# A change to a kernel

A Trainium2 kernel in raw Bass. Each change is traced through the code before it is run; then its result is given, and at the end why.

## The inputs

The reference program's inputs, by name, type and shape:

~~~text
x: float32 [4, 512, 256]
ctx_1024: float32 [4, 512, 256]
mask_SxS2_bk1: bool [512, 512]
L0_xattn_Wq: float32 [256, 256]
L0_xattn_bq: float32 [256]
L0_xattn_Wk: float32 [256, 256]
L0_xattn_bk: float32 [256]
L0_xattn_Wv: float32 [256, 256]
L0_xattn_bv: float32 [256]
L0_xattn_Wo: float32 [256, 256]
L0_xattn_bo: float32 [256]
L0_ffn_W1: float32 [8, 256, 1024]
L0_ffn_b1: float32 [8, 1024]
L0_ffn_W2: float32 [8, 1024, 256]
L0_ffn_b2: float32 [8, 256]
L0_ffn_Wr: float32 [256, 8]
L0_ffn_br: float32 [8]
L1_xattn_wq_w: float32 [256, 1024]
L1_xattn_wq_b: float32 [1024]
L1_xattn_wk_w: float32 [256, 1024]
L1_xattn_wk_b: float32 [1024]
L1_xattn_wv_w: float32 [256, 1024]
L1_xattn_wv_b: float32 [1024]
L1_xattn_mk: float32 [1, 128, 1024]
L1_xattn_mv: float32 [1, 128, 1024]
L1_xattn_wo_w: float32 [1024, 256]
L1_xattn_wo_b: float32 [256]
L1_ffn_qweights: int32 [6, 256, 256]
L1_ffn_scales: float32 [6, 256, 16]
L1_ffn_biases: float32 [6, 256]
L1_ffn_lora_a: float32 [6, 32, 256]
L1_ffn_lora_b: float32 [6, 256, 32]
L1_ffn_ln_gamma: float32 [3, 256]
L1_ffn_ln_beta: float32 [3, 256]
~~~

## The kernel

This version passes the check below. Parts that the changes do not touch are left out, as marked.

~~~python
from contextlib import ExitStack
import concourse.bass as bass
from concourse import mybir
F32 = mybir.dt.float32
F32R = mybir.dt.float32r
BF16 = mybir.dt.bfloat16
I32 = mybir.dt.int32
U32 = mybir.dt.uint32
U8 = mybir.dt.uint8
ALU = mybir.AluOpType
ACT = mybir.ActivationFunctionType
AX = mybir.AxisListType.X
P = 128
B, S, D = 4, 512, 256
NT = S // P
DC = D // P
N_TILES = B * NT
# ... lines 18 to 25 left out
H1, DK = 16, 64
MEM = P
PAIRS = H1 // 2
KT1 = NT + 1
# ... lines 30 to 40 stand in the diff
    def at(self, b, n):
        assert isinstance(b, int) or self.first * self.per + self.before + n > 0
        return b * self.per + (self.before + n)
    def wait(self, eng, b, n):
        at = self.at(b, n)
        if not isinstance(at, int) or at > 0:
            eng.wait_ge(self.sem, at)
    def wait_apart(self, eng, b, n, met, at):
        value = self.at(b, n)
        if not isinstance(value, int):
            value = eng.to_reg(value)
        eng.wait_ge(met, at)
        eng.wait_ge(self.sem, value)
def attention0(nc, x_all, A, held):
    with ExitStack() as ctx:
        def sb(name, shape, dt=F32):
            return ctx.enter_context(nc.sbuf_tensor("a0_" + name, shape, dt))
        def ps(name, shape, dt=F32):
            return ctx.enter_context(nc.psum_tensor("a0_" + name, shape, dt))
        def sem(name):
            return ctx.enter_context(nc.semaphore("a0_" + name))
        M_BANKS = 3
# ... lines 63 to 68 left out
        ident = sb("ident", [P, P])
# ... lines 70 to 90 left out
        probs = sb("probs", [P, 4, 2, S])
# ... lines 92 to 95 left out
        o_norm = sb("o_norm", [P, NG0, S])
        p_s = ps("p_s", [P, 2, 2, S])
        p_m = ps("p_m", [P, M_BANKS, S])
# ... lines 99 to 157 left out
        def _(sp):
# ... lines 159 to 171 left out
            def stack(b, half):
                at = 8 * (half % 2)
                for n, (stack, parts) in enumerate(halves):
                    split_ready.wait(sp, b, 2 * half + n + 1)
                    for k, part in enumerate(parts):
                        sp.dma_start(stack[DH0 * k:DH0 * (k + 1), at:at + G0, :].bitcast(F32),
                                     part[0:P // 2, n, :].bitcast(F32)).then_inc(stacked[0].sem, 16)
            def stack_last(half):
                at = 8 * (half % 2) + G0
                for n, (stack, parts) in enumerate(halves):
                    for k, part in enumerate(parts):
                        sp.dma_start(stack[DH0 * k:DH0 * (k + 1), at:at + G0, :].bitcast(F32),
                                     part[P // 2:P, n, :].bitcast(F32)).then_inc(stacked[1].sem, 16)
            def bring_maxima(b, g):
                nm_ready.wait(sp, b, g + 1)
                at = G0 * (g % NG0)
# ... lines 188 to 209 left out
        def _(pool):
# ... lines 211 to 226 left out
            def bias(b):
# ... lines 228 to 238 left out
        def _(act):
# ... lines 240 to 244 left out
            def project(b, half, n, m):
                split_ready.wait(act, b, 2 * half + n - 1)
                for count in stacked:
                    count.wait(act, b, 16 * 6 * half)
                at = half % 2
# ... lines 250 to 253 left out
            def exps(b, g, j):
# ... lines 255 to 257 left out
                act.activation(probs[:, j % 4, :, :], p_s[:, j % 2, :, :], ACT.Exp).then_inc(exp_done.sem, 1)
            def read_output(b, g):
                pv_done.wait(act, b, NT * (g + 1))
                act.activation(o_norm[:, g, :], p_o[:], ACT.Copy).then_inc(o_read.sem, 1)
# ... lines 262 to 291 left out
        def _(dve):
            bv_slots = bv[:].rearrange("p (h s) -> p h s", s=SLOT)
            def begin_norm(b):
# ... lines 295 to 303 left out
                dve.tensor_scalar(rstd[:], mean_var[:, :, 1], EPS, None, ALU.add).then_inc(stats_done.sem, 1)
# ... lines 305 to 317 left out
            def values(b, fill, i):
                m = fill.bank()
                m_full.wait(dve, b, fill.n)
                dve.tensor_tensor(v[:, 2 * i:2 * i + 2, :, 0:DH0], m.rearrange("p (t h d) -> p t h d", t=2, h=H0),
                                  bv_slots[:, :, 0:DH0].unsqueeze(1).broadcast_to([P, 2, H0, DH0]),
                                  ALU.add).then_inc(m_free.sem, 1)
            def split(b, half, n):
                hi_ready.wait(dve, b, 2 * half + n + 1)
                if n == 0:
                    for count in stacked:
                        count.wait(dve, b, 16 * 6 * half)
# ... lines 329 to 340 left out
            def normalize(b, fill, freed, g):
# ... lines 342 to 347 left out
                dve.tensor_tensor(o_norm[:, g, :], o_norm[:, g, :], recip[:], ALU.mult).then_inc(norm_ready.sem, 1)
# ... lines 349 to 420 left out
        def _(pe):
            class Banks(Fill):
# ... lines 423 to 425 left out
                def free(self, count=m_free, n=None):
                    if len(self.readers) >= M_BANKS:
                        before, at = self.readers[-M_BANKS]
                        before.wait(pe, self.b, at)
# ... lines 430 to 443 left out
            def project(b, banks, half, n):
# ... lines 445 to 451 left out
                at = P * (half % 2)
# ... lines 453 to 556 left out
            with pe.Fori(0, B - 1) as b:
                turn(b, True)
            turn(B - 1, False)
class Attention1Weights:
# ... lines 561 to 563 left out
    def __init__(self, nc, ctx):
        def sb(name, shape):
            return ctx.enter_context(nc.sbuf_tensor("a1_" + name, shape, F32))
        each, lins = DC * self.HD, NLIN * DC * D
        space = sb("space", [P, 3 * each])
        assert 3 * each == 2 * lins
# ... lines 570 to 577 left out
        self.stats = sb("row_stats", [P, N_TILES, 6])
        self.mean_var = sb("row_mean_var", [P, N_TILES, 2])
        self.rstd = sb("row_rstd", [P, N_TILES])
        self.ffn_in = ctx.enter_context(nc.semaphore("a1_ffn_in"))
        self.bqk = sb("bqk", [P, 2, PAIRS])
        self.loaded = ctx.enter_context(nc.semaphore("a1_weights_in"))
# ... lines 584 to 592 left out
def mixture_attention1(nc, x_all, A, held):
    with ExitStack() as ctx:
        def sb(name, shape, dt=F32):
            return ctx.enter_context(nc.sbuf_tensor("a1_" + name, shape, dt))
        def ps(name, shape, dt=F32):
            return ctx.enter_context(nc.psum_tensor("a1_" + name, shape, dt))
# ... lines 599 to 606 stand in the diff
        BRING, RANK = 3, 2
        QUERY_PARTS, KEY_PARTS = 3, 5
        assert PAIRS % HELD == 0
        wq, wk, wv, bv, bo, bqk = held.wq, held.wk, held.wv, held.bv, held.bo, held.bqk
        with ExitStack() as until_experts_end:
            w1, w2 = (until_experts_end.enter_context(nc.sbuf_tensor("a1_" + name, shape, F32))
                      for name, shape in (("w1", [P, RING, DC, FF]), ("w2", [P, RING, FC, D])))
# ... lines 614 to 617 left out
        probs = sb("probs", [P, KT1, 2, S])
        back = probs[:, 0:NT].rearrange("p k i (t d) -> p (k i t) d", d=D)
        xn_all = back
        o_norm = sb("o_norm", [P, PAIRS, S])
        e_xn_t = o_norm[:, 0:4].rearrange("p (u c) n -> p u c n", u=2)
        zeros = o_norm[:, 4:7].rearrange("p a n -> p (a n)")
        xn = o_norm[:, PAIRS - 2:PAIRS, :].rearrange("p a (t d) -> p (a t) d", d=D)
        v = sb("v", [P, 2, NT, 2 * P])
# ... lines 626 to 647 stand in the diff
        br = sb("br", [P, E])
        ident = sb("ident", [P, P])
        ones = sb("ones", [P, P])
        minus_half = sb("minus_half", [P, NT])
        e_stats, e_mean_var, e_rstd = held.stats, held.mean_var, held.rstd
        top = sb("top", [P, N_TILES])
        e_total = sb("e_total", [P, N_TILES])
        chosen = sb("chosen", [P, N_TILES])
        ends = sb("ends", [P, 2, 2 * E])
        first = sb("first", [P, E])
        slot_f = sb("slot_f", [P, N_TILES])
        owner_f = sb("owner_f", [P, TILES])
        b1 = sb("b1", [P, RING, FC])
# ... lines 661 to 673 left out
        neg_max = sb("neg_max", [2 * NT, P], F32R)
        recip = sb("recip", [P, S])
        p_s = ps("p_s", [P, 2, 2, S])
        M_BANKS = 3
# ... lines 678 to 702 stand in the diff
                 ("out", "score", "score", "maximum", "maximum", "maximum", "times_v", "value"),
                 ("out", "score", "score", "maximum", "maximum", "maximum", "times_v", "value"),
                 ("out", "score", "score", "maximum", "maximum", "times_v", "rows"),
                 ("out", "score", "maximum", "maximum", "total", "score", "turn", "times_v"))
        ROW_FILLS = 2
        PER_MAX = 2 * (NT + 1)
        def steps(p, kt, ahead, behind):
            for what in STEPS[kt]:
                if what == "value" and (p % 2 or p == PAIRS - 2 and not ahead):
                    continue
                if what == "rows" and (p != PAIRS - 4 or not ahead):
# ... lines 714 to 722 left out
        FILLS = {"query": 1, "key": 1, "maximum": 1, "turn": 1, "value": 1, "rows": ROW_FILLS, "out": 1, "total": 1}
        DVE_FILLS = {"maximum": 1, "value": 1, "rows": ROW_FILLS, "out": 1, "total": 1}
# ... lines 725 to 732 left out
        assert PER % M_BANKS == 0
# ... lines 734 to 756 left out
        OPENING = (("key", 0), ("values", 0), ("key", 1), ("values", 1), ("key", 2), ("rows", 0), ("query", 0), ("query", 1),
                   ("maxima", 0), ("query", 2), ("maxima", 1))
        OPENING_FILLS = {"values": 1, "rows": ROW_FILLS, "maxima": PER_MAX + 1}
# ... lines 760 to 765 left out
        class Fill:
            def __init__(self, start=0):
                self.n = start
            def bank(self):
                self.n += 1
                return p_m[:, (BASE + self.n - 1) % M_BANKS, :]
# ... lines 772 to 774 left out
        def _(sp):
            sp.dma_start(wr[:], A["L0_wr"]).then_inc(e_loaded, 16)
            sp.dma_start(br[:], A["L0_br"].partition_broadcast(P)).then_inc(e_loaded, 16)
            for dst, src in ((xn_t[:].rearrange("p c n -> p (c n)"), A["L1_mk"]), (mem_v[:], A["L1_mv"])):
# ... lines 779 to 807 stand in the diff
                                 (hi[0:P:2], hi[1:P:2], lo[0:P:2], lo[1:P:2])):
# ... lines 809 to 819 stand in the diff
                                 part[:, n, :].bitcast(F32)).then_inc(landed, 16)
            def stack_key(p, n, landed):
                s = 2 * (p % HELD)
                for dst, part in zip(key_halves(k_hl, lambda half, i: half[:, s + i, :]),
                                     (hi[0:P:2], hi[1:P:2], lo[0:P:2], lo[1:P:2])):
                    sp.dma_start(dst.bitcast(F32), part[:, n, :].bitcast(F32)).then_inc(landed, 16)
# ... lines 826 to 852 left out
                stack_key(p, KEY_AT[p], k_first[p])
            for p in range(BRING):
                split_ready.wait(sp, -1, 2 * PAIRS + BRING + p + 1)
# ... lines 856 to 862 stand in the diff
                turn(b, True)
            turn(B - 1, False)
        @block.gpsimd
        def _(pool):
            pool.memset(zeros[:], 0.0).then_inc(e_filled, 1)
            pool.memset(ident[:], 0.0)
# ... lines 869 to 875 left out
            pool.affine_select(out=ident[:], in_=ident[:], compare_op=ALU.not_equal, fill=1.0, base=0,
# ... lines 877 to 885 left out
            pool.iota(expert_id[:], pattern=[[0, N_TILES], [1, E]], base=-E, channel_multiplier=0,
                      allow_small_or_imprecise_dtypes=True)
            pool.iota(steps_of[:], pattern=[[0, E], [CT, STEPS_OF]], base=0, channel_multiplier=0,
                      allow_small_or_imprecise_dtypes=True)
            pool.iota(tile_id[:], pattern=[[1, TILES], [0, E]], base=0, channel_multiplier=0,
                      allow_small_or_imprecise_dtypes=True).then_inc(e_consts, 1)
            pool.wait_ge(cleared, 16 * ZERO_PARTS)
            pool.wait_ge(slots_ready, 1)
            for t in range(N_TILES):
                pool.indirect_dma_start(out=A["x_slots"], out_offset=bass.IndirectOffsetOnAxis(ap=slot[:, t:t + 1], axis=0),
# ... lines 896 to 906 stand in the diff
            def bias(b):
                xn_ready.wait(pool, b, 1 + 1)
                xb = x_all[:, bass.ds((b + 1) * NT, NT), :]
                pool.tensor_tensor(xb, xb, bo[:].unsqueeze(1).broadcast_to([P, NT, D]), ALU.add)\
                    .then_inc(biased.sem, 1)
            def add_tile(b, p, kt):
# ... lines 913 to 915 left out
                pool.tensor_tensor(probs[:, kt], probs[:, kt - 1], probs[:, kt], ALU.add)\
                    .then_inc(tile_added.sem, 1)
            def turn(b, ahead):
                for p in range(PAIRS):
                    if ahead and p == PAIRS - 5:
                        invert_deviation(b)
                    if not ahead and p == PAIRS - 1:
                        pool.wait_ge(f_stats_done, 3)
                        r = e_rstd[:, 0:N_TILES - NT].rearrange("p (u t) -> p u t", t=NT)
                        pool.tensor_tensor(r, r, minus_half[:].unsqueeze(1).broadcast_to([P, B - 1, NT]), ALU.pow)
                    for kt in range(1, KT1):
                        add_tile(b, p, kt)
# ... lines 928 to 934 stand in the diff
                pool.indirect_dma_start(out=back[:, t, :], out_offset=None, in_=A["y_slots"],
                                        in_offset=bass.IndirectOffsetOnAxis(ap=slot[:, t:t + 1], axis=0))\
                    .then_inc(gathered[t // NT], 16)
            bias(-1)
            turn(0, True)
            with pool.Fori(1, B - 1) as b:
# ... lines 941 to 943 left out
        def _(act):
            for u in range(B):
                act.wait_ge(e_turned_rows, u + 1)
                if u >= 2:
                    act.wait_ge(l_full, u - 1)
                for c in range(DC):
                    last = act.activation(e_xn_t[:, u % 2, c, :], p_h[:, 2 * (u % 2) + c, :], ACT.Copy)
# ... lines 951 to 968 stand in the diff
                if isinstance(b, int) and b == 0 and p == BRING:
                    for landed in q_first:
                        act.wait_ge(landed, 16 * QUERY_PARTS)
                    for landed in k_first:
                        act.wait_ge(landed, 16 * KEY_PARTS)
                act.activation(hi[:, n, :], m, ACT.Identity, bias=bqk[:, n, p % PAIRS:p % PAIRS + 1])\
                   .then_inc(hi_ready.sem, 1)
            def exps(b, p, kt, total):
# ... lines 977 to 981 left out
                act.activation(probs[:, kt, :, :], p_s[:, (KT1 * p + kt) % 2, :, :], ACT.Exp).then_inc(exp_done.sem, 1)
            def read_output(b, p):
                pv_done.wait(act, b, KT1 * (p + 1))
                norm_ready.wait(act, b, p - 1)
                act.activation(o_raw[:, p % 2, :], p_o[:], ACT.Copy).then_inc(o_read.sem, 1)
# ... lines 987 to 1010 left out
            def open_project(n, p, at, freed):
# ... lines 1012 to 1015 left out
                act.activation(hi[:, at, :], m, ACT.Identity, bias=bqk[:, n, p:p + 1]).then_inc(hi_ready.sem, 1)
# ... lines 1017 to 1033 left out
        def _(dve):
            def measure(u):
# ... lines 1036 to 1043 left out
                dve.tensor_scalar(e_rstd[:, NT * u:NT * (u + 1)], e_mean_var[:, NT * u:NT * (u + 1), 1], EPS, None,
                                  ALU.add).then_inc(e_stats_done, 1)
# ... lines 1046 to 1066 left out
            step(dve.tensor_tensor(logits[:], p_l[:], br[:].unsqueeze(1).broadcast_to([P, N_TILES, E]), ALU.add))
# ... lines 1068 to 1075 left out
            step(dve.tensor_reduce(e_total[:], e_exps[:], AX, ALU.add))
            dve.reciprocal(gate[:], e_total[:])
            dve.wait_ge(ranked, 1)
            step(dve.tensor_copy(upto[:, 0, N_TILES:, :], p_rank_sum.rearrange("p (t e) -> p t e", e=E)))
            for k in range(4):
                was, now = upto[:, k % 2], upto[:, (k + 1) % 2]
                step(dve.tensor_tensor(now[:, N_TILES:, :], was[:, N_TILES:, :],
                                       was[:, N_TILES - (1 << k):2 * N_TILES - (1 << k), :], ALU.add))
            counts = upto[:, 0, 2 * N_TILES - 1, :]
            step(dve.tensor_tensor(over[:], counts.unsqueeze(2).broadcast_to([P, E, STEPS_OF]), steps_of[:], ALU.is_gt))
            step(dve.tensor_reduce(ends[:, 0, E:], over[:], AX, ALU.add))
            for k in range(3):
                was, now = ends[:, k % 2], ends[:, (k + 1) % 2]
                step(dve.tensor_tensor(now[:, E:], was[:, E:], was[:, E - (1 << k):2 * E - (1 << k)], ALU.add))
            step(dve.tensor_scalar(first[:], ends[:, 1, E - 1:2 * E - 1], float(CT), None, ALU.mult))
            step(dve.tensor_tensor(place[:], upto[:, 0, N_TILES - 1:2 * N_TILES - 1, :],
                                   first[:].unsqueeze(1).broadcast_to([P, N_TILES, E]), ALU.add))
            step(dve.tensor_tensor(place[:], p_rank.rearrange("p (t e) -> p t e", e=E), place[:], ALU.add))
            step(dve.tensor_tensor(place[:], place[:], one_hot[:], ALU.mult))
            step(dve.tensor_reduce(slot_f[:], place[:], AX, ALU.add))
            dve.tensor_copy(slot[:], slot_f[:]).then_inc(slots_ready, 1)
            step(dve.tensor_tensor(past[:], tile_id[:], ends[:, 1, E:].unsqueeze(1).broadcast_to([P, TILES, E]),
                                   ALU.is_ge))
            step(dve.tensor_reduce(owner_f[:], past[:], AX, ALU.add))
            dve.tensor_scalar(owner[:], owner_f[:], float(E - 1), None, ALU.min).then_inc(owner_ready, 1)
            dve.wait_ge(held.loaded, held.LOADS)
            dve.wait_ge(loaded, 16 * 2)
            flat = lambda t: t[:].rearrange("p c n -> p (c n)")
            dve.tensor_scalar(bqk[:, 0, :], bqk[:, 0, :], DK ** -0.5, None, ALU.mult).then_inc(bqk_ready, 1)
            dve.tensor_scalar(wq[:], wq[:], DK ** -0.5, None, ALU.mult).then_inc(scaled, 1)
# ... lines 1106 to 1120 stand in the diff
                    dve.scalar_tensor_tensor(out=x_all[:, t, :], in0=back[:, t, :], scalar=gate[:, t:t + 1],
                                             in1=x_all[:, t, :], op0=ALU.mult, op1=ALU.add).then_inc(combined, 1)
            def begin_norm(b):
                xb = x_all[:, bass.ds((b + 1) * NT, NT), :]
# ... lines 1125 to 1132 left out
                dve.tensor_scalar(rstd[:], mean_var[:, :, 1], EPS, None, ALU.add).then_inc(stats_done.sem, 1)
            def end_norm(b):
                xb = x_all[:, bass.ds((b + 1) * NT, NT), :]
# ... lines 1136 to 1147 left out
            def values(b, fill, group, half):
# ... lines 1149 to 1151 left out
                dve.tensor_tensor(v[:, group % 2, 2 * half:2 * half + 2, :], m.rearrange("p (t d) -> p t d", t=2),
                                  cols.unsqueeze(1).broadcast_to([P, 2, 2 * P]), ALU.add).then_inc(m_free.sem, 1)
# ... lines 1154 to 1185 left out
            def normalize(b, p, m, n, freed):
# ... lines 1187 to 1191 left out
                dve.tensor_tensor(o_norm[:, p % PAIRS, :], o_raw[:, p % 2, :], recip[:], ALU.mult).then_inc(norm_ready.sem, 1)
            def add_output(b, fill, t, back):
# ... lines 1194 to 1198 left out
                dve.tensor_tensor(xb[:, t, :], xb[:, t, :], m[:, 0:D], ALU.add).then_inc(m_free.sem, 1)
            def measure_ahead(b):
# ... lines 1201 to 1209 left out
                dve.tensor_scalar(e_rstd[:, 0:N_TILES - NT], e_mean_var[:, 0:N_TILES - NT, 1], EPS, None,
                                  ALU.add).then_inc(f_stats_done, 1)
# ... lines 1212 to 1220 left out
            def add_lora(b, fill, lin):
# ... lines 1222 to 1225 left out
                dve.tensor_tensor(w, w, m.rearrange("p (c d) -> p c d", c=DC), ALU.add).then_inc(m_free.sem, 1)
# ... lines 1227 to 1286 left out
            for what, p in OPENING:
# ... lines 1288 to 1297 left out
                elif what == "query":
# ... lines 1299 to 1301 left out
                    elif p == 1:
                        combine(2)
                        combine(3)
                        dve.wait_ge(combined, N_TILES)
# ... lines 1306 to 1311 left out
            with dve.Fori(1, B - 1) as b:
# ... lines 1313 to 1315 left out
        def _(pe):
            def turn_tokens(u):
# ... lines 1318 to 1320 left out
                for t in range(NT):
                    for c in range(DC):
                        mm = pe.transpose(p_h[:, 2 * (u % 2) + c, P * t:P * (t + 1)],
                                          xn_all[:, NT * u + t, P * c:P * (c + 1)], ident[:])
# ... lines 1325 to 1337 left out
                    turn_tokens(u + 1)
                score_rows(u)
            pe.wait_ge(hot_ready, 1)
            hot = one_hot[:].rearrange("p t e -> p (t e)")
# ... lines 1342 to 1375 stand in the diff
                    self.b, self.freed, self.readers = b, freed, list(readers)
                def free(self, count=m_free, n=None):
                    if len(self.readers) >= M_BANKS:
                        before, at = self.readers[-M_BANKS]
                        before.wait(pe, self.b, at)
# ... lines 1381 to 1387 left out
            def turn_rows(b, banks):
                xn_ready.wait(pe, b, 1 + 1)
                each = NT // ROW_FILLS
                for i in range(ROW_FILLS):
                    m = banks.free()
                    for c in range(DC):
                        for k in range(each):
                            mm = pe.transpose(m[:, (c * each + k) * P:(c * each + k + 1) * P],
                                              xn[:, each * i + k, c * P:(c + 1) * P], ident[:])
                    done(mm)
            def project(b, banks, p, n):
# ... lines 1399 to 1405 left out
                at = P * (p % PAIRS)
                for c in range(DC):
                    mm = pe.matmul(m, w[:, c, at:at + P], src[:, c, :], start=(c == 0), stop=(c == DC - 1))
                done(mm)
            def values(b, banks, group, half):
                m = banks.free()
                at = 2 * P * (group % 4)
                for i in range(2):
                    t = 2 * half + i
# ... lines 1415 to 1418 left out
            def maximum(b, banks, p, i, first=None):
                head, t = i % 2, i // 2
                s = 2 * (p % HELD) + head
                rows = slice(DK * head, DK * (head + 1))
# ... lines 1423 to 1485 left out
            def lora(banks, lin):
                m = banks.free()
                rows = slice(LR * (lin // 2), LR * (lin // 2 + 1))
# ... lines 1489 to 1584 left out
def feed_forward1(nc, x_all, A, held):
    with ExitStack() as ctx:
        def sb(name, shape, dt=F32):
            return ctx.enter_context(nc.sbuf_tensor("f1_" + name, shape, dt))
        def ps(name, shape, dt=F32):
            return ctx.enter_context(nc.psum_tensor("f1_" + name, shape, dt))
        def sem(name):
            return ctx.enter_context(nc.semaphore("f1_" + name))
        BLOCKS = NLIN // 2
        w = held.scale
        bias = sb("bias", [P, NLIN, D])
        gamma, beta = sb("gamma", [P, BLOCKS, DC]), sb("beta", [P, BLOCKS, DC])
        ident = sb("ident", [P, P])
# ... lines 1598 to 1604 left out
        p_t = ps("p_t", [P, 2, DC, S])
        p_y = ps("p_y", [P, 2, NT, D])
# ... lines 1607 to 1614 left out
        cleared, consts, loaded = sem("cleared"), sem("consts"), sem("loaded")
        stats_done, rstd_ready = sem("stats_done"), sem("rstd_ready")
        h_ready, y_ready = sem("h_ready"), sem("y_ready")
# ... lines 1618 to 1623 left out
        def _(sp):
            sp.dma_start(bias[:].rearrange("p l d -> p (l d)"), A["f1_bias"].partition_broadcast(P)).then_inc(loaded, 16)
# ... lines 1626 to 1633 left out
        def _(pool):
            pool.memset(ident[:], 0.0)
            pool.memset(minus_half[:], -0.5).then_inc(cleared, 1)
            pool.wait_ge(cleared, 1)
# ... lines 1638 to 1642 left out
            def add_bias(blk, u):
                pool.wait_ge(t_full, step_at(blk, 0, u) + 1)
                pool.tensor_tensor(h[:, u], h[:, u], bias[:, 2 * blk + 1, :].unsqueeze(1).broadcast_to([P, NT, D]),
                                   ALU.add).then_inc(biased, 1)
            invert_deviation(-1, B - 1)
            pool.wait_ge(loaded, LOADS)
            for blk, u in RUNS:
                add_bias(blk, u)
                invert_deviation(blk, u)
                if blk == BLOCKS - 1:
                    pool.wait_ge(biased, B * blk + u + 1)
                    xu = x_all[:, u * NT:(u + 1) * NT, :]
                    pool.tensor_tensor(xu, xu, h[:, u], ALU.add).then_inc(joined, 1)
        @block.scalar
        def _(act):
            act.wait_ge(loaded, LOADS)
            for k, (blk, second, u) in enumerate(STEPS):
                act.wait_ge(t_full, k + 1)
                for c in range(DC):
                    if second:
                        last = act.activation(y_t[:, u, c, :], p_t[:, k % 2, c, :], ACT.Gelu,
                                              bias=beta[:, blk, c:c + 1], scale=gamma[:, blk, c:c + 1])
# ... lines 1665 to 1668 left out
        def _(dve):
            def measure(blk, u, src):
# ... lines 1671 to 1679 left out
                dve.tensor_scalar(rstd[:, u, :], mean_var[:, u, :, 1], EPS, None, ALU.add).then_inc(stats_done, 1)
# ... lines 1681 to 1694 left out
            def begin(k, blk, u):
                dve.wait_ge(lin_full, k + 1)
                dve.tensor_tensor(y[:, u], p_y[:, k % 2], bias[:, 2 * blk, :].unsqueeze(1).broadcast_to([P, NT, D]),
                                  ALU.add).then_inc(lin_read, 1)
                dve.wait_ge(lin_read, k + 1)
                measure(blk, u, y[:, u])
            def end(k, blk, u):
# ... lines 1702 to 1708 left out
                dve.tensor_tensor(into, p_y[:, k % 2], into, ALU.add).then_inc(lin_read, 1)
# ... lines 1710 to 1716 left out
        def _(pe):
            pe.wait_ge(consts, 1)
            def turn(k):
                blk, second, u = STEPS[k]
                src = (h, y)[second]
                if second:
                    pe.wait_ge(y_ready, B * blk + u + 1)
                elif blk == 0:
                    pe.wait_ge(h_ready, u + 1)
# ... lines 1726 to 1756 left out
def lay_out(inputs):
    import numpy as np
    a = {k: np.asarray(v) for k, v in inputs.items()}
    def rows(w):
# ... lines 1761 to 1765 left out
    turned = lambda w: w.reshape(-1, 4, 4, DH0).transpose(0, 1, 3, 2).reshape(-1, D)
# ... lines 1767 to 1812 left out
    A = {k: nc.dram_tensor("in_" + k, v.shape, U8 if v.dtype == bool else mybir.dt.from_np(v.dtype),
                              kind="ExternalInput").ap()
         for k, v in arrays.items()}
    A["out"] = nc.dram_tensor("out", [B, S, D], F32, kind="ExternalOutput").ap()
    for name in ("x_slots", "y_slots"):
        A[name] = nc.dram_tensor(name, [TILES * CT, D], F32, kind="Internal").ap()
# ... lines 1819 to 1827 left out
~~~

## The check

Each version is built for the chip and then run in the instruction-level simulator with its race detector on. The run must end, and the outputs must be finite and agree with the reference within bounds. A version can fail by a data race, a semaphore race, a deadlock, NaN or inf, wrong values, a read of memory that it has not written, or a refusal by the build. The simulator fills memory that was never written with NaN and refuses most reads of bytes that still belong to an earlier tile. The race detector takes semaphore waits and drains, with what follows from them, as order. Queue order serves between TensorE's matmuls and transposes, except in the row-tile case below; on another engine it does not order a compute instruction's write after an earlier compute instruction's read, whatever the distance. It also counts as data races, when nothing orders them, two engines on one PSUM bank and 32-partition quadrant, reads included; two matmuls from different row tiles of one tiling mode into one bank and quadrant; and two Pool instructions in which different Q7 cores both read or both write the same 16 partitions, the cores being counted from each operand's start partition. A wait on an engine's compute instruction covers its earlier compute instructions. Most reads of SBUF or PSUM bytes last written under another tensor's name are refused, padding included.

## Change 1, to the kernel above

~~~diff
--- before.py
+++ after.py
@@ -30,11 +30,9 @@
 NLIN, LR, GROUP = 6, 32, 16
 E, FF = 8, 1024
 FC = FF // P
-CT = 256
-TT = CT // P
+CT = P
 TILES = B * S // CT + E - 1
 RING = 3
-assert TILES % RING == 0
 class Count:
     def __init__(self, sem, per, before=0, first=0):
         self.sem, self.per, self.before, self.first = sem, per, before, first
@@ -599,8 +597,9 @@
         def sem(name):
             return ctx.enter_context(nc.semaphore("a1_" + name))
         STEPS_OF = B * S // CT
-        TURNS = TILES // RING
-        ZERO_PARTS = 5
+        HALVES = FF // S
+        ZERO_ROWS = 6 * P
+        ZERO_PARTS = -(-TILES * CT // ZERO_ROWS)
         HD = H1 * DK
         ROWS = DK + 1
         HELD = 4
@@ -626,22 +625,22 @@
         scrap = sb("o_raw", [P, 2, S])
         o_raw = scrap
         v_rows = v[:].rearrange("p g t d -> p (g t d)")
-        e_rows = v_rows[:, 0:RING * TT * D].rearrange("p (r t d) -> p r t d", r=RING, t=TT)
-        rows_t = o_raw[:].rearrange("p a (c n) -> p a c n", c=DC)
+        e_rows = v_rows[:, 0:RING * D].rearrange("p (r d) -> p r d", r=RING)
+        rows_t = o_raw[:, :, 0:DC * CT].rearrange("p a (c n) -> p a c n", c=DC)
         small = o_raw[:].rearrange("p a n -> p (a n)")
         before = small[:, 0:P]
         expert_id, one_hot, logits, shifted, e_exps = (
             small[:, P * i:P * (i + 1)].rearrange("p (t e) -> p t e", e=E) for i in range(1, 6))
-        tile_id, past = (small[:, P * i:P * i + TILES * E].rearrange("p (t e) -> p t e", e=E) for i in range(6, 8))
-        hidden = probs[:, NT].rearrange("p i (c n) -> p (i c) n", n=CT)
+        tile_id, past = (small[:, P * i:P * i + TILES * E].rearrange("p (t e) -> p t e", e=E) for i in (6, 3))
+        h_rows = o_norm[:, 0:4].rearrange("p (b a) n -> p b (a n)", b=2)
+        hidden = o_norm[:, 4:8].rearrange("p (b a) (c n) -> p b (a c) n", b=2, n=CT)
         small_2 = probs[:, NT].rearrange("p i n -> p (i n)")
         upto = small_2[:, 0:4 * N_TILES * E].rearrange("p (k t e) -> p k t e", k=2, e=E)
         place = small_2[:, 4 * N_TILES * E:5 * N_TILES * E].rearrange("p (t e) -> p t e", e=E)
         over, steps_of = (small_2[:, at:at + E * STEPS_OF].rearrange("p (e k) -> p e k", e=E)
                           for at in (5 * N_TILES * E, 5 * N_TILES * E + E * STEPS_OF))
-        yb = sb("yb", [P, RING * (TT + 1) * D])
-        y = yb[:, 0:RING * TT * D].rearrange("p (r t d) -> p r t d", r=RING, t=TT)
-        b2 = yb[:, RING * TT * D:RING * (TT + 1) * D].rearrange("p (r d) -> p r d", r=RING)
+        yb = sb("yb", [P, PAIRS * D])
+        y, b2 = (yb[:, RING * D * i:RING * D * (i + 1)].rearrange("p (r d) -> p r d", r=RING) for i in range(2))
         wo = yb[:, 0:PAIRS * D].rearrange("p (a d) -> p a d", d=D)
         slot, gate, owner = sb("slot", [P, N_TILES], U32), sb("gate", [P, N_TILES]), sb("owner", [P, TILES], I32)
         wr = sb("wr", [P, DC, E])
@@ -678,25 +677,21 @@
         p_mo = ps("p_mo", [P, M_BANKS + 1, S])
         p_m, p_o = p_mo[:, 0:M_BANKS, :], p_mo[:, M_BANKS, :]
         p_h = p_s[:].rearrange("p a i n -> p (a i) n")
-        p_y = p_mo[:, M_BANKS - 1:M_BANKS + 1, :]
-        p_t = p_m[:, 0, :].rearrange("p (c n) -> p c n", c=DC)
+        p_y = p_mo[:, 3, 0:D]
+        p_t = p_mo[:, 0, 0:DC * CT].rearrange("p (c n) -> p c n", c=DC)
+        p_ht = p_mo[:, 1:3, :].rearrange("p a (c n) -> p (a c) n", n=CT)
         p_l = p_m[:, 1, 0:N_TILES * E].rearrange("p (t e) -> p t e", e=E)
-        p_rank, p_rank_sum = p_y[:, 0, 0:N_TILES * E], p_y[:, 1, 0:N_TILES * E]
+        p_rank, p_rank_sum = p_mo[:, 2, 0:N_TILES * E], p_mo[:, 3, 0:N_TILES * E]
         cleared, e_filled, e_consts, e_loaded = sem("cleared"), sem("e_filled"), sem("e_consts"), sem("e_loaded")
         e_stats_done, e_rstd_ready, e_xn_ready = sem("e_stats_done"), sem("e_rstd_ready"), sem("e_xn_ready")
         e_turned_rows, copied, l_full = sem("e_turned_rows"), sem("copied"), sem("l_full")
         shifted_ready, exps_ready, hot_ready = sem("shifted_ready"), sem("exps_ready"), sem("hot_ready")
         ranked, step_done = sem("ranked"), sem("step_done")
         slots_ready, owner_ready, scattered = sem("slots_ready"), sem("owner_ready"), sem("scattered")
-        rows_in = [Count(sem(f"rows_in{r}"), 16) for r in range(RING)]
-        w_in = [Count(sem(f"w_in{r}"), 64) for r in range(RING)]
-        turned = Count(sem("turned"), RING)
-        rows_t_ready = Count(sem("rows_t_ready"), RING)
-        h_full = Count(sem("h_full"), RING * FC)
-        h_ready = Count(sem("h_ready"), RING * FC)
-        h_used = Count(sem("h_used"), RING * FC)
-        y_ready = Count(sem("y_ready"), RING)
-        y_stored = Count(sem("y_stored"), 16 * RING)
+        rows_in, w1_in, w2_in = ([sem(f"{k}_in{r}") for r in range(RING)] for k in ("rows", "w1", "w2"))
+        turned, rows_t_ready = sem("turned"), sem("rows_t_ready")
+        h_full, h_copied, ht_full = sem("h_full"), sem("h_copied"), sem("ht_full")
+        h_ready, h_used, y_ready, y_stored = sem("h_ready"), sem("h_used"), sem("y_ready"), sem("y_stored")
         gathered = [sem(f"gathered{u}") for u in range(B)]
         combined = sem("combined")
         STEPS = (("query", "score", "score", "key", "times_v"),
@@ -779,29 +774,34 @@
                 sp.dma_start(dst, src).then_inc(loaded, 16)
             sp.dma_start(ctx_t[:], A["ctx_t"][0]).then_inc(ctx_in.sem, 16)
             sp.wait_ge(e_filled, 1)
-            part = TILES * CT // ZERO_PARTS
-            for i in range(ZERO_PARTS):
-                sp.dma_start(A["x_slots"][i * part:(i + 1) * part, :].rearrange("(p r) d -> p (r d)", p=P),
-                             zeros[:]).then_inc(cleared, 16)
-            def load_weights(i, r):
-                e = sp.value_load(owner[0:1, bass.ds(i * RING + r, 1)], min_val=0, max_val=E - 1)
+            for at in range(0, TILES * CT, ZERO_ROWS):
+                n = min(ZERO_ROWS, TILES * CT - at)
+                sp.dma_start(A["x_slots"][at:at + n, :].rearrange("(p r) d -> p (r d)", p=P),
+                             zeros[:, 0:n // P * D]).then_inc(cleared, 16)
+            def load_first(n):
+                r = n % RING
+                e = sp.value_load(owner[0:1, n:n + 1], min_val=0, max_val=E - 1)
                 sp.dma_start(w1[:, r, :, :], A["L0_w1"][bass.ds(e, 1)].rearrange("o p c f -> p (o c) f"))\
-                  .then_inc(w_in[r].sem, 16)
+                  .then_inc(w1_in[r], 16)
+            def load_second(n):
+                r = n % RING
+                e = sp.value_load(owner[0:1, n:n + 1], min_val=0, max_val=E - 1)
                 sp.dma_start(b1[:, r, :], A["L0_b1"][bass.ds(e, 1)].rearrange("o p c -> p (o c)"))\
-                  .then_inc(w_in[r].sem, 16)
+                  .then_inc(w2_in[r], 16)
                 sp.dma_start(b2[:, r, :], A["L0_b2"][bass.ds(e, 1)].rearrange("o p d -> p (o d)"))\
-                  .then_inc(w_in[r].sem, 16)
+                  .then_inc(w2_in[r], 16)
                 sp.dma_start(w2[:, r, :, :], A["L0_w2"][bass.ds(e, 1)].rearrange("o p c d -> p (o c) d"))\
-                  .then_inc(w_in[r].sem, 16)
-            def load_rows(i, r):
-                sp.dma_start(e_rows[:, r, :, :], A["x_slots"][bass.ds((i * RING + r) * CT, CT), :]
-                             .rearrange("(t p) d -> p t d", p=P)).then_inc(rows_in[r].sem, 16)
+                  .then_inc(w2_in[r], 16)
+            def load_rows(n):
+                sp.dma_start(e_rows[:, n % RING, :], A["x_slots"][n * CT:(n + 1) * CT, :])\
+                  .then_inc(rows_in[n % RING], 16)
             sp.wait_ge(owner_ready, 1)
-            for r in range(RING):
-                load_weights(0, r)
+            for n in range(RING):
+                load_first(n)
+                load_second(n)
             sp.wait_ge(scattered, 16 * N_TILES)
-            for r in range(RING):
-                load_rows(0, r)
+            for n in range(RING):
+                load_rows(n)
             sp.wait_ge(prep, 3)
             sp.wait_ge(filled_s, 1)
             for dst, part in zip(key_halves(mem_hl, lambda half, i: half[:, i].rearrange("p a n -> p (a n)")),
@@ -809,11 +809,13 @@
                 sp.dma_start(dst.bitcast(F32), part.rearrange("p a n -> p (a n)").bitcast(F32)).then_inc(mem_in, 16)
             sp.dma_start(mem_h1[0:DK].rearrange("p i a n -> p i (a n)").bitcast(F32),
                          hi[:].rearrange("p a n -> p (a n)").bitcast(F32)).then_inc(mem_in, 16)
-            with sp.Fori(0, TURNS - 1) as i:
-                for r in range(RING):
-                    y_ready.wait(sp, i, r + 1)
-                    load_rows(i + 1, r)
-                    load_weights(i + 1, r)
+            for n in range(TILES - RING):
+                sp.wait_ge(turned, n + 1)
+                load_rows(n + RING)
+                sp.wait_ge(h_full, HALVES * (n + 1))
+                load_first(n + RING)
+                sp.wait_ge(y_ready, n + 1)
+                load_second(n + RING)
             def stack_query(p, n, landed):
                 for dst, part in ((q_hh[0:DK], hi), (q_hh[DK:P], hi), (q_lm[0:DK], lo)):
                     sp.dma_start(dst[:, 2 * (p % HELD):2 * (p % HELD) + 2, :].bitcast(F32),
@@ -856,7 +858,7 @@
                 stack_query(p, QUERY_AT[p], q_first[p])
                 if p:
                     bring_maxima(-1, PAIRS + p - 1)
-            sp.wait_ge(y_stored.sem, 16 * TILES)
+            sp.wait_ge(y_stored, 16 * TILES)
             sp.dma_start(wo, A["L1_wo"]).then_inc(wo_in, 16)
             turn(0, True)
             with sp.Fori(1, B - 1) as b:
@@ -896,11 +898,9 @@
                                         in_=xn_all[:, t, :], in_offset=None).then_inc(scattered, 16)
             pool.wait_ge(scattered, 16 * N_TILES)
             pool.memset(k_h1[:].bitcast(F32), 1.0).then_inc(filled_s, 1)
-            with pool.Fori(0, TURNS) as i:
-                for r in range(RING):
-                    y_ready.wait(pool, i, r + 1)
-                    pool.dma_start(A["y_slots"][bass.ds((i * RING + r) * CT, CT), :]
-                                   .rearrange("(t p) d -> p t d", p=P), y[:, r, :, :]).then_inc(y_stored.sem, 16)
+            for n in range(TILES):
+                pool.wait_ge(y_ready, n + 1)
+                pool.dma_start(A["y_slots"][n * CT:(n + 1) * CT, :], y[:, n % RING, :]).then_inc(y_stored, 16)
             def invert_deviation(b):
                 stats_done.wait(pool, b, 3 + 3)
                 pool.tensor_tensor(rstd[:], rstd[:], minus_half[:], ALU.pow).then_inc(rstd_ready.sem, 1)
@@ -928,7 +928,7 @@
                     if ahead and p == PAIRS - 2:
                         bias(b)
             pool.wait_ge(held.loaded, held.LOADS)
-            pool.wait_ge(y_stored.sem, 16 * TILES)
+            pool.wait_ge(y_stored, 16 * TILES)
             for t in range(N_TILES):
                 if t == 2 * NT:
                     invert_deviation(-1)
@@ -951,18 +951,15 @@
                 last.then_inc(copied, 1)
             act.wait_ge(shifted_ready, 1)
             act.activation(e_exps[:], shifted[:], ACT.Exp).then_inc(exps_ready, 1)
-            with act.Fori(0, TURNS) as i:
-                for r in range(RING):
-                    for c in range(FC):
-                        n = FC * r + c
-                        h_full.wait(act, i, n + 1)
-                        if c == 0:
-                            w_in[r].wait(act, i, 64)
-                        if n >= 4:
-                            h_used.wait(act, i, n - 3)
-                        act.activation(hidden[:, c % 4, :], p_h[:, c % 4, 0:CT], ACT.Gelu, bias=b1[:, r, c:c + 1])\
-                           .then_inc(h_ready.sem, 1)
-                h_used.wait(act, i, RING * FC)
+            for n in range(TILES):
+                for c in range(FC):
+                    if c % (FC // HALVES) == 0:
+                        act.wait_ge(ht_full, HALVES * n + c // (FC // HALVES) + 1)
+                    if c == 0:
+                        act.wait_ge(w2_in[n % RING], 48 * (n // RING + 1))
+                    act.activation(hidden[:, n % 2, c, :], p_ht[:, c, :], ACT.Gelu, bias=b1[:, n % RING, c:c + 1])\
+                       .then_inc(h_ready, 1)
+            act.wait_ge(h_used, TILES)
             def project(b, p, n, m):
                 split_ready.wait(act, b, 2 * p + n - 1)
                 stacked.wait(act, b, 16 * (QUERY_PARTS + KEY_PARTS) * p)
@@ -1106,15 +1103,28 @@
             dve.tensor_copy(flat(hi), flat(xn_t)).then_inc(prep, 1)
             dve.wait_ge(prep, 1)
             dve.tensor_tensor(flat(lo), flat(xn_t), flat(hi).bitcast(F32), ALU.subtract).then_inc(prep, 2)
-            with dve.Fori(0, TURNS) as i:
-                for r in range(RING):
-                    turned.wait(dve, i, r + 1)
-                    dve.tensor_copy(rows_t[:, r % 2, :, :], p_t[:]).then_inc(rows_t_ready.sem, 1)
-                    h_used.wait(dve, i, FC * (r + 1))
-                    if r:
-                        y_stored.wait(dve, i, 16 * r)
-                    dve.tensor_tensor(y[:, r, :, :], p_y[:, :, 0:D], b2[:, r, :].unsqueeze(1).broadcast_to([P, TT, D]),
-                                      ALU.add).then_inc(y_ready.sem, 1)
+            def copy_rows(n):
+                dve.wait_ge(turned, n + 1)
+                dve.tensor_copy(rows_t[:, n % 2, :, :], p_t[:]).then_inc(rows_t_ready, 1)
+            def copy_hidden(n):
+                for half in range(HALVES):
+                    dve.wait_ge(h_full, HALVES * n + half + 1)
+                    dve.tensor_copy(h_rows[:, n % 2, S * half:S * (half + 1)], p_h[:, HALVES * (n % 2) + half, :])\
+                       .then_inc(h_copied, 1)
+            def add_bias(n):
+                dve.wait_ge(h_used, n + 1)
+                if n:
+                    dve.wait_ge(y_stored, 16 * n)
+                dve.tensor_tensor(y[:, n % RING, :], p_y, b2[:, n % RING, :], ALU.add).then_inc(y_ready, 1)
+            copy_rows(0)
+            copy_rows(1)
+            copy_hidden(0)
+            for n in range(TILES):
+                if n + 1 < TILES:
+                    copy_hidden(n + 1)
+                if n + 2 < TILES:
+                    copy_rows(n + 2)
+                add_bias(n)
             def combine(u):
                 dve.wait_ge(gathered[u], 16 * NT)
                 for t in range(NT * u, NT * (u + 1)):
@@ -1342,34 +1352,52 @@
             pe.matmul(p_rank, before[:], hot, start=True, stop=True)
             pe.matmul(p_rank_sum, ones[:], hot, start=True, stop=True).then_inc(ranked, 1)
             pe.wait_ge(slots_ready, 1)
-            with pe.Fori(0, TURNS) as i:
-                for r in range(RING):
-                    rows_in[r].wait(pe, i, 16)
-                    for t in range(TT):
-                        for c in range(DC):
-                            mm = pe.transpose(p_t[:, c, P * t:P * (t + 1)], e_rows[:, r, t, P * c:P * (c + 1)], ident[:])
-                    mm.then_inc(turned.sem, 1)
-                    w_in[r].wait(pe, i, 64)
-                    rows_t_ready.wait(pe, i, r + 1)
-                    for c in range(FC + 2):
-                        if c < FC:
-                            n = FC * r + c
-                            if n >= 4:
-                                h_ready.wait(pe, i, n - 3)
-                            for k in range(DC):
-                                mm = pe.matmul(p_h[:, c % 4, 0:CT], w1[:, r, k, P * c:P * (c + 1)],
-                                               rows_t[:, r % 2, k, :], start=(k == 0), stop=(k == DC - 1))
-                            mm.then_inc(h_full.sem, 1)
-                        if c >= 2:
-                            d = c - 2
-                            h_ready.wait(pe, i, FC * r + d + 1)
-                            if d == 0 and r:
-                                y_ready.wait(pe, i, r)
-                            for t in range(TT):
-                                mm = pe.matmul(p_y[:, t, 0:D], hidden[:, d % 4, P * t:P * (t + 1)], w2[:, r, d, :],
-                                               start=(d == 0), stop=(d == FC - 1))
-                            mm.then_inc(h_used.sem, 1)
-                y_ready.wait(pe, i, RING)
+            def turn_rows_in(n):
+                pe.wait_ge(rows_in[n % RING], 16 * (n // RING + 1))
+                if n:
+                    pe.wait_ge(rows_t_ready, n)
+                for c in range(DC):
+                    mm = pe.transpose(p_t[:, c, :], e_rows[:, n % RING, P * c:P * (c + 1)], ident[:])
+                mm.then_inc(turned, 1)
+            def first_product(n):
+                pe.wait_ge(w1_in[n % RING], 16 * (n // RING + 1))
+                pe.wait_ge(rows_t_ready, n + 1)
+                if n >= 2:
+                    pe.wait_ge(h_copied, HALVES * (n - 1))
+                for half in range(HALVES):
+                    for k in range(DC):
+                        mm = pe.matmul(p_h[:, HALVES * (n % 2) + half, :], rows_t[:, n % 2, k, :],
+                                       w1[:, n % RING, k, S * half:S * (half + 1)], start=(k == 0), stop=(k == DC - 1))
+                    mm.then_inc(h_full, 1)
+            def turn_hidden(n):
+                if n:
+                    pe.wait_ge(h_ready, FC * n)
+                for c in range(FC):
+                    if c % (FC // HALVES) == 0:
+                        pe.wait_ge(h_copied, HALVES * n + c // (FC // HALVES) + 1)
+                    mm = pe.transpose(p_ht[:, c, :], h_rows[:, n % 2, P * c:P * (c + 1)], ident[:])
+                    if (c + 1) % (FC // HALVES) == 0:
+                        mm.then_inc(ht_full, 1)
+            def second_product(n):
+                pe.wait_ge(w2_in[n % RING], 48 * (n // RING + 1))
+                if n:
+                    pe.wait_ge(y_ready, n)
+                for d in range(FC):
+                    pe.wait_ge(h_ready, FC * n + d + 1)
+                    mm = pe.matmul(p_y, hidden[:, n % 2, d, :], w2[:, n % RING, d, :],
+                                   start=(d == 0), stop=(d == FC - 1))
+                mm.then_inc(h_used, 1)
+            turn_rows_in(0)
+            turn_rows_in(1)
+            first_product(0)
+            for n in range(TILES):
+                turn_hidden(n)
+                if n + 1 < TILES:
+                    first_product(n + 1)
+                if n + 2 < TILES:
+                    turn_rows_in(n + 2)
+                second_product(n)
+            pe.wait_ge(y_ready, TILES)
             class Banks(Fill):
                 def __init__(self, b, start=0, freed=0, readers=()):
                     super().__init__(start)
~~~

### Trace

1. Hunks in order.
- Constants: `CT` 256→128, so `TILES` = 2048//128+7 = 23, `STEPS_OF` = 16; `TT` and the ring assert go.
- `HALVES` = 2, `ZERO_ROWS` = 768, `ZERO_PARTS` = ceil(2944/768) = 4.
- Views: `e_rows`, `rows_t` shrink; `past` moves to column 384 of `small`; `h_rows`, `hidden` move into `o_norm`; `yb` becomes [P, 2048].
- PSUM: `p_y` bank 3 of `p_mo`, `p_t` bank 0, new `p_ht` banks 1–2; `p_rank`, `p_rank_sum` stay on banks 2, 3.
- Semaphores: plain `rows_in`, `w1_in`, `w2_in`, new `h_copied`, `ht_full`.
- SP: zero fill in four parts, split loads, unrolled refill.
- Pool: unrolled store to `y_slots`.
- ACT: Gelu from `p_ht`.
- DVE: `copy_rows`, `copy_hidden`, `add_bias`.
- PE: four stages, pipelined.

2. Small views. With `N_TILES`*`E` = 128: `tile_id` takes 768..952 of 1024; `past` takes 384..568, over `logits` (384..512) and part of `shifted` (512..640). Can the write of `past` meet ACT's read of `shifted`? The reduce into `e_total` needs `exps_ready` (its wait is in lines left out), and the `step` chain follows it. `steps_of` ends at 640+128+128 = 896 of 1024. `slot_f` tops out below 23*128 = 2944 rows. All inside bounds.

3. Zero fill. Starts 0, 768, 1536, 2304; n = 768, 768, 768, 640. Source widths 1536 and 1280; `zeros` holds 3*512 = 1536. Four DMAs give `cleared` = 64 = `16 * ZERO_PARTS`. `hidden` (rows 4..7 of `o_norm`) overlays `zeros` (4..6): Gelu follows `ht_full`, `rows_in`, `scattered`, and Pool's `wait_ge(cleared, …)`. Ordered. `h_rows` overlays `e_xn_t`, read by PE before `ranked`; the first write waits on `h_full`, a later PE instruction.

4. SP refill. `load_rows(n+3)` overwrites slot n%3 after `turned` ≥ n+1, the transposes that read it. `load_first(n+3)` waits `h_full` ≥ 2(n+1), both halves of `first_product(n)`. `load_second(n+3)` waits `y_ready` ≥ n+1: `add_bias(n)` read `b2` and waited `h_used` ≥ n+1, which follows `h_ready` ≥ 8n+8, so `w2` and `b1` readers are done. Can a wait be met by the next load's increments? For slot 0: `w2_in` 48, then 96 only after `y_ready` ≥ 1, itself behind PE's, and through `h_ready` ACT's, wait for 48. `rows_in` and `w1_in` are gated likewise by `turned` and `h_full`. `add_bias` reads `b2` after PE's `w2_in` wait, through `h_used`.

5. Cycle through SP. SP waits `prep` ≥ 3 and `filled_s` before the refill; both come before the DVE and Pool loops. PE trip 1 needs `turn_rows_in(3)`: SP needs `turned` ≥ 1 only. Trip 2 needs `first_product(3)`: `h_full` ≥ 2, met in the prologue; and `turn_rows_in(4)`: SP must pass `y_ready` ≥ 1, from `second_product(0)` in trip 0. In general rows m need `y_ready` ≥ m−3 while PE is in trip m−2; `add_bias(m-4)` needs only trips up to m−4. No cycle. Last SP trip n = 19 loads tile 22.

6. PE and DVE order. PE trip n: `turn_hidden(n)` needs `copy_hidden(n)`, issued in DVE trip n−1 behind `add_bias(n-2)`, needing `first_product(n)` from PE trip n−1. DVE trip n: `copy_hidden(n+1)`, `copy_rows(n+2)`, `add_bias(n)` follow PE's own order in trip n. `second_product(n)` waits `y_ready` ≥ n, DVE trip n−1. Every wait points backwards.

7. `p_t`, bank 0. `turn_rows_in(n)` waits `rows_t_ready` ≥ n, the copy of tile n−1; the copy waits `turned`. `rows_t[:, n%2]` is rewritten by `copy_rows(n+2)` after `turned` ≥ n+3, which PE issues after `first_product(n+1)`, so the read by `first_product(n)` is covered. First writes: `copy_rows(0)` covers columns 0..256 of `small` (`before`, `expert_id`), `copy_rows(1)` columns 512..768 (`shifted`, `e_exps`, the tail of `past` 512..568). Does the write follow DVE's `tensor_reduce(owner_f[:], past[:])`? That is a `step`, and `turned` descends from `load_rows`, after SP's `owner_ready` wait. Closed.

8. `p_h`, four banks. Tile n uses banks 2(n%2), 2(n%2)+1; each matmul is 512 fp32 columns, one bank, M = 128. `first_product(2)` waits `h_copied` ≥ 2, both copies of tile 0; `first_product(22)` waits 42, tile 20's second copy. DVE reads half 0 at `h_full` ≥ 2n+1 while PE writes half 1, a different bank. `h_rows[:, n%2]` is rewritten by `copy_hidden(n+2)` after `h_full` ≥ 2n+5, from PE trip n+1, later than `turn_hidden(n)`.

9. `p_ht`. Chunks are 128 columns: c 0..3 in bank 1, c 4..7 in bank 2. ACT reads bank 1 at `ht_full` ≥ 2n+1 while PE writes bank 2; it reads bank 2 at 2n+2. `turn_hidden(n)` waits `h_ready` ≥ 8n, all eight Gelus of tile n−1. The Trainium skill, "PSUM — Partial Sum Buffer", states that four transposes packed in one bank are fine since nothing accumulates. First use: bank 1 held `p_l`, bank 2 `p_rank`, both read by DVE before `slots_ready`, which PE waits for. `p_rank_sum` in bank 3 likewise precedes `p_y`.

10. `hidden`. The removed `h_used.wait(act, i, n - 3)` guarded the overwrite. Does anything replace it? Gelu of tile n waits `ht_full` ≥ 2n+1, raised by `turn_hidden(n)`, which PE issues after `second_product(n-1)` and so after the reader `second_product(n-2)`; a wait on an engine's compute instruction covers its earlier compute instructions. The trailing `act.wait_ge(h_used, TILES)` equals the final count 23.

11. `p_y`, `y`, `y_stored`. One group of eight matmuls per tile, issued contiguously, alone in bank 3; `y_ready` ≥ n frees it. `add_bias(n)` waits `y_stored` ≥ 16n. Can two stores fill that count together? Store n waits `y_ready` ≥ n+1, which follows the wait for 16n, so one store is in flight at a time. `y` and `b2` end at 1536 of 2048; `wo` loads after 16*23 = 368.

12. Values. `first_product`: `rows_t` [d, token] transposed times `w1` [d, f] gives [token, f]; transposed back to [f, token], chunk c matches `b1[:, r, c]`. `second_product` gives [token, D]; `b2` is [P, D]. `first` scales by `float(CT)`; an expert can need 16 tiles, and the three-step scan runs over 8 experts. All operands are fp32 under the same tensor names as their writers; spare tiles read zeroed rows.

13. After the loop. `hidden` slot 1 overlays `xn` (rows 6, 7). Slot 1 is last written for tile 21 and read by `second_product(21)`; DVE has waited `h_used` ≥ 23 before its later code. The lines that write `xn` are left out. `back` no longer overlaps `hidden`. Semaphores grow by about five; SBUF shrinks nothing and `yb` keeps 3*3*256 = 2304 → 2048 columns.

14. Registers. The refill is now unrolled: `sp.value_load` runs twice per tile, 46 times on SP, where before it ran three times plus three in a loop body. Whether the builder frees each register is not printed, and the Trainium skill does not say; no printed line shows a refusal.

15. Weighing. No race, semaphore fault or cycle was found. The riskiest new access is ACT's rewrite of `hidden[:, n % 2]` without an `h_used` wait, closed by `act.wait_ge(ht_full, …)` together with PE's order of `turn_hidden` after `second_product`. The open item is the 46 `value_load` calls, which could end in a build refusal. The forecast is a pass.

Verdict before the run: it passes the check (chance of passing: 62 in 100).

### Result

The version passed the check. It also gave the right result on a Trainium2 chip.

## Why change 1 passed

A near version failed with a data race:

~~~text
PsumBankConflict: PSUM bank conflict (core 0): Activation READ(a1_p_mo) and the earlier PE WRITE(a1_p_mo) both use PSUM bank 5, partitions 0-31, and nothing orders them: the earlier instruction is PE instruction #1294 and engine Activation is only synchronized with PE instructions through #1291.
Prior Instruction I-7813 :  PE Matmult out=[dt.float32@a1_p_mo_set+896:[[2048, 128], [1, 128]]] in=[dt.float32@a1_ident_set:[[128, 128], [1, 128]], dt.float32@a1_o_norm_set+384:[[4096, 128], [1, 128]]] start_tensor_calc=True stop_tensor_calc=True is_transpose=True tile_size=(128, 128) tile_position=(0, 0)  update:S[a1_ht_full]++1
[cut]
~~~

From that version to this one:

~~~diff
--- before.py
+++ after.py
@@ -954,5 +954,6 @@
             for n in range(TILES):
                 for c in range(FC):
-                    act.wait_ge(ht_full, FC * n + c + 1)
+                    if c % (FC // HALVES) == 0:
+                        act.wait_ge(ht_full, HALVES * n + c // (FC // HALVES) + 1)
                     if c == 0:
                         act.wait_ge(w2_in[n % RING], 48 * (n // RING + 1))
@@ -1375,5 +1376,7 @@
                     if c % (FC // HALVES) == 0:
                         pe.wait_ge(h_copied, HALVES * n + c // (FC // HALVES) + 1)
-                    pe.transpose(p_ht[:, c, :], h_rows[:, n % 2, P * c:P * (c + 1)], ident[:]).then_inc(ht_full, 1)
+                    mm = pe.transpose(p_ht[:, c, :], h_rows[:, n % 2, P * c:P * (c + 1)], ident[:])
+                    if (c + 1) % (FC // HALVES) == 0:
+                        mm.then_inc(ht_full, 1)
             def second_product(n):
                 pe.wait_ge(w2_in[n % RING], 48 * (n // RING + 1))
~~~

The most exposed place is `p_ht = p_mo[:, 1:3, :]`, eight 128-column fp32 chunks in two banks: c 0..3 in the first, c 4..7 in the second. PE writes them by transpose and ScalarE reads them for the Gelu. The rule comes from the Trainium skill, "PSUM — Partial Sum Buffer": two engines on one bank and quadrant collide even at disjoint columns, so the guard goes by bank.

The kernel raises `ht_full` only under `if (c + 1) % (FC // HALVES) == 0`, after c = 3 and c = 7. ScalarE waits for `HALVES * n + c // (FC // HALVES) + 1` at c = 0 and c = 4. It enters a bank only when all four transposes into it are done. `pe.wait_ge(h_ready, FC * n)` keeps the next tile's transposes out until all eight Gelus are done.

The near version signalled per chunk, `act.wait_ge(ht_full, FC * n + c + 1)`. Its message names the PE transpose I-7813 writing `a1_p_mo_set+896`, which is 512 + 3*128, chunk 3 of the first bank. ScalarE was synchronized only through #1291 while that write is #1294, three later, so the reader is likely the Gelu of chunk 0. The near version on a chip: not run.

The trace in hindsight. The forecast was right. Step 9 decided it: chunks 0..3 and 4..7 were mapped to separate banks and the waits 2n+1 and 2n+2 matched to them. Step 15 ranked the rewrite of `hidden` as riskiest; the near version broke at `p_ht` instead.

Step 13 is false twice. "SBUF shrinks nothing" is false: `yb` falls from 2304 to 2048 columns. "`back` no longer overlaps `hidden`" implies an overlap that never existed: `back` is `probs[:, 0:NT]` and the old `hidden` was `probs[:, NT]`. Its semaphore figure holds: the block goes from 3+3+7 = 13 to 9+9 = 18.

Steps 2 and 13 rested on left-out lines (the `exps_ready` wait, the writers of `xn`). The pass settles step 14's doubt: the build accepted 46 `value_load` calls.

To carry over. When several PE transposes or matmul outputs are packed into one PSUM bank and another engine reads them, map each chunk to its bank and check that the reader's wait covers the last write into that bank, not only the chunk it reads.
